# A change to a kernel

A Trainium2 kernel in Tile. Each change is traced through the code before it is run; then its result is given, and at the end why.

## The inputs

From the reference program:

~~~python
kernel_name = 'mk_gps_d2_gnn_r8_627e7e'
~~~

The reference program's inputs, by name, type and shape:

~~~text
x: float32 [1250, 512]
src: int32 [40000]
dst: int32 [40000]
edge_attr_64: float32 [40000, 64]
L0_gnn_W_l: float32 [512, 512]
L0_gnn_b_l: float32 [512]
L0_gnn_W_r: float32 [512, 512]
L0_gnn_gamma: float32 [512]
L0_gnn_beta: float32 [512]
L0_mix_W_qk: float32 [1024, 512]
L0_ffn_attn_norm_w: float32 [512]
L0_ffn_wq: float32 [512, 512]
L0_ffn_wk: float32 [512, 512]
L0_ffn_wv: float32 [512, 512]
L0_ffn_wo: float32 [512, 512]
L0_ffn_ffn_norm_w: float32 [512]
L0_ffn_router_w: float32 [512, 8]
L0_ffn_w1: float32 [8, 512, 2048]
L0_ffn_w2: float32 [8, 2048, 512]
L1_gnn_u: float32 [1, 16]
L1_gnn_W1: float32 [576, 1024]
L1_gnn_b1: float32 [1024]
L1_gnn_W2: float32 [1024, 512]
L1_gnn_b2: float32 [512]
L1_mix_w_qkv: float32 [512, 1536]
L1_mix_proj_mat: float32 [8, 64, 64]
L1_mix_w_proj: float32 [512, 512]
L1_mix_b_proj: float32 [512]
L1_ffn_router_w: float32 [512, 8]
L1_ffn_w1: float32 [8, 512, 256]
L1_ffn_b1: float32 [8, 256]
L1_ffn_w2: float32 [8, 256, 512]
L1_ffn_b2: float32 [8, 512]
~~~

## The kernel

This version passes the check below. Parts that the changes do not touch are left out, as marked.

~~~python
import contextlib
import numpy as np
import concourse.bass as bass
import concourse.tile as tile
from concourse import mybir
F32 = mybir.dt.float32
F32R = mybir.dt.float32r
F16 = mybir.dt.float16
BF16 = mybir.dt.bfloat16
I32 = mybir.dt.int32
U32 = mybir.dt.uint32
AF = mybir.ActivationFunctionType
OP = mybir.AluOpType
AX = mybir.AxisListType
PSUM = bass.MemoryType.PSUM
DRAM = bass.MemoryType.DRAM
IND = bass.IndirectOffsetOnAxis
P = 125
NT = 10
N = P * NT
D = 512
KB = D // 128
CH = ((0, 500), (500, 500), (1000, 250))
NE = 40000
EG = 80
EJ = 4
EW = 38
EH = 8
# ... lines 29 to 31 left out
BS, BT, BM = 3, 3, 1
# ... lines 33 to 39 left out
class Gps:
    def __init__(self, tc, I, out, caps0, caps1, upto=99, dump=None):
        self.tc, self.nc, self.I, self.out = tc, tc.nc, I, out
        self.caps0, self.caps1 = caps0, caps1
        self.upto, self.dump = upto, dump or {}
        self.n = 0
    def pool(self, name, bufs=1, side=None, space=None):
        kw = {} if space is None else {"space": space}
        if side is not None:
            kw["side"] = side
        if space is not DRAM:
            kw["reuse_waits"] = "tile"
        return self.tc.tile_pool(name=name, bufs=bufs, **kw)
    def nm(self, s):
        self.n += 1
        return f"{s}_{self.n}"
    def split(self, hi, lo, src, hi_eng="act", lo_eng="dve"):
        nc = self.nc
        if hi_eng == "act":
            nc.scalar.activation(hi, src, AF.Copy)
        elif hi_eng == "dve":
            nc.vector.tensor_copy(hi, src)
        else:
            nc.gpsimd.tensor_copy(hi, src)
        e = nc.vector if lo_eng == "dve" else nc.gpsimd
        e.tensor_tensor(lo, src, hi.bitcast(F32), op=OP.subtract)
# ... lines 66 to 80 left out
    def load_w(self, raw_pool, pool, src, m, tag, dma=None, lo_eng="dve", hi_eng="act", kb=KB, raw_tag="wraw"):
# ... lines 82 to 84 left out
        for k in range(kb):
            raw = raw_pool.tile([128, m], F32, tag=raw_tag, name=self.nm(raw_tag))
            (dma or nc.sync).dma_start(raw, src[:, k, :])
            self.split(hi[:, k, :], lo[:, k, :], raw, lo_eng=lo_eng, hi_eng=hi_eng)
        return hi, lo
    def mm3(self, out, terms, start=True, stop=True):
        nc = self.nc
        seq = []
        for (ah, al), (bh, bl) in terms:
            seq += [(ah, bh), (ah, bl), (al, bh)]
        for i, (a, b) in enumerate(seq):
            nc.tensor.matmul(out, a, b, start=start and i == 0, stop=stop and i == len(seq) - 1)
# ... lines 97 to 99 left out
    def emit(self):
        nc, tc = self.nc, self.tc
        with contextlib.ExitStack() as es:
# ... lines 103 to 108 left out
            for name, shape, d in (("iota", [128, EH], F32), ("tri", [P, P], BF16), ("one", [P, 128], BF16),
                                   ("caps", [128, 2, EH], F32), ("e2", [2 * EH, EH], F32), ("tok", [P, NT], F32)):
                C[name] = c.tile(shape, d, name="c" + name)
                nc.scalar.dma_start(C[name], self.I["c_" + name])
            self.rdeg = self.dram.tile([1, N], F32, name="rdeg")
            self.B = self.dram.tile([EH * N, D + 4], F32, name="B")
            self.layer0()
    def layer0(self):
        nc, tc, I = self.nc, self.tc, self.I
        keep = contextlib.ExitStack()
        with contextlib.ExitStack() as es:
            acc = self.acc = self.dram.tile([N, D], F32, name="acc")
            self.t0 = self.dram.tile([N, D], F32, name="t0d")
            with contextlib.ExitStack() as e2:
                pT = e2.enter_context(self.pool("l0t"))
                xT = self.xT = (pT.tile([128, KB, N], F32R, name="xTh"), pT.tile([128, KB, N], F32R, name="xTl"))
                right = contextlib.ExitStack()
                pN = right.enter_context(self.pool("l0n", side="right"))
                self.xN = (pN.tile([P, NT, D], F32R, name="xNh"), pN.tile([P, NT, D], F32R, name="xNl"))
                pA = right.enter_context(self.pool("l0a", side="right"))
                self.A = pA.tile([P, N * NT], F16, name="A")
                self.front(pA)
                pM = e2.enter_context(self.pool("l0m"))
                mT = (pM.tile([128, KB, N], F32R, name="mTh"), pM.tile([128, KB, N], F32R, name="mTl"))
# ... lines 133 to 136 left out
                self.edge = keep.enter_context(self.pool("edge", side="right"))
                self.at1 = es.enter_context(self.pool("at1", side="right"))
                self.prepare()
                hp = contextlib.ExitStack()
                pH = hp.enter_context(self.pool("l0h", side="right"))
                hT = pH.tile([128, KB, N], F32, name="hT")
                self.gnn0(mT, hT, Wr)
            slots = es.enter_context(self.pool("slots", bufs=12))
            U = self.pre0(hT, slots)
# ... lines 146 to 152 stand in the diff
            self.edge_general()
            self.layer1()
    def edges(self, pA, one, wk, ps):
        nc, tc, I, ident = self.nc, self.tc, self.I, self.ident
        io = self.io = pA.tile([P, P + EW * NT], F16, name="io")
        nc.scalar.dma_start(io, I["iota16"])
        ep = contextlib.ExitStack()
        tmp = ep.enter_context(self.pool("fre", side="right"))
        t = lambda s, w=P * EJ: tmp.tile([EG, w], F32, name="e" + s)
        sf, df, sh, sl, dr, ky, st = t("sf"), t("df"), t("sh"), t("sl"), t("dr"), t("ky"), t("st", 4)
        si = tmp.tile([EG, P * EJ], I32, name="si")
        di = tmp.tile([EG, P * EJ], I32, name="di")
        nc.scalar.dma_start(di, I["dst"])
        nc.scalar.dma_start(si, I["src"])
# ... lines 167 to 170 left out
        nc.vector.tensor_scalar(st[:, 0:1], st[:, 0:1], float(N - EW), None, op0=OP.min)
        nc.vector.tensor_tensor(st[:, 2:3], st[:, 1:2], st[:, 0:1], op=OP.subtract)
        nc.vector.tensor_scalar(st[:, 3:4], st[:, 0:1], float(NT), None, op0=OP.mult)
        nc.vector.tensor_scalar(dr, df, st[:, 0:1], None, op0=OP.subtract)
        nc.vector.tensor_scalar(sh, sf, 1.0 / P, -62.0 / P, op0=OP.mult, op1=OP.add)
        nc.vector.tensor_scalar(sh, sh, MAGIC, None, op0=OP.add)
        nc.vector.tensor_scalar(sh, sh, MAGIC, None, op0=OP.subtract)
        nc.vector.scalar_tensor_tensor(sl, sh, -float(P), sf, op0=OP.mult, op1=OP.add)
# ... lines 179 to 186 left out
        for v, dst in ((ky, kyT), (sl, slT), (dr, drT)):
            pt = ps.tile([P, EJ, EG], F32, tag="mm", name=self.nm("pe"))
            for j in range(EJ):
                nc.tensor.transpose(pt[:, j, :], v[:, j * P:(j + 1) * P], ident[:EG, :EG])
            nc.scalar.activation(dst, pt, AF.Copy)
        nsl = pA.tile([P, EA, EG], F32, name="nsl")
        nc.scalar.activation(nsl, slT[:, :EA, :], AF.Copy, scale=-1.0)
        nc.scalar.dma_start(self.drd, drT.rearrange("p a b -> p (a b)"))
        pb = ps.tile([1, 3, EG], F32, tag="mm", name="pb")
        for j, k in enumerate((0, 3, 2)):
            nc.tensor.transpose(pb[:, j, :], st[:, k:k + 1], ident[:EG, :EG])
        nc.vector.tensor_copy(self.baseI, pb[:, 0, :])
        nc.vector.tensor_copy(base10, pb[:, 1, :])
        nc.vector.tensor_reduce(self.span, pb[:, 2, :], AX.X, OP.max)
        ep.close()
        adds = []
        def group(g, psh):
            a = wk.tile([P, EJ, P], F16, tag="oa", bufs=4, name=self.nm("oa"))
            for j in range(EJ):
                if j < EA:
                    sq = wk.tile([P, P], F16, tag="sq", bufs=4, name=self.nm("sq"))
                    nc.scalar.activation(sq, io[:, :P], AF.Square, bias=nsl[:, j, g:g + 1])
                    nc.scalar.activation(a[:, j, :], sq, AF.Relu, scale=-1.0, bias=1.0)
# ... lines 210 to 216 left out
            with tc.issue_after(adds[-3].ins) if len(adds) > 2 else contextlib.nullcontext():
                at = nc.vector.value_load(base10[:, g:g + 1], min_val=0, max_val=(N - EW) * NT)
# ... lines 219 to 221 left out
    def front(self, pA):
        nc, tc, I = self.nc, self.tc, self.I
        A, ident, xT, xN = self.A, self.ident, self.xT, self.xN
        es = contextlib.ExitStack()
        one = es.enter_context(self.pool("fr1", bufs=1))
        wk = es.enter_context(self.pool("frw", bufs=2))
        nc.gpsimd.memset(A, 0.0)
        psm = es.enter_context(self.pool("psm", bufs=2, space=PSUM))
# ... lines 230 to 264 left out
        W = {}
# ... lines 266 to 273 left out
            k32 = wk.tile([P, D], F32, tag="k32", name=self.nm("k32"))
# ... lines 275 to 301 left out
        Q = {}
# ... lines 303 to 310 left out
            q32 = wk.tile([128, 500], F32, tag="k32", name=self.nm("q32"))[:, :n]
# ... lines 312 to 348 left out
    def neighbours(self, pA, mT):
        nc, tc, I = self.nc, self.tc, self.I
        A, xN = self.A, self.xN
        Av = A.rearrange("p (d s) -> p s d", s=NT)
        with contextlib.ExitStack() as es:
# ... lines 354 to 356 left out
            ps = es.enter_context(self.pool("psa", bufs=4, space=PSUM))
# ... lines 358 to 391 left out
    def general(self, mT, flag):
# ... lines 393 to 395 left out
        with contextlib.ExitStack() as es:
# ... lines 397 to 399 left out
            ps = es.enter_context(self.pool("psge", space=PSUM))
# ... lines 401 to 404 left out
            pb = ps.tile([P, EG], F32, tag="s", name="gpb")
# ... lines 406 to 411 left out
            W = BK * NB // NT
            acc = one.tile([P, W, NT], F32, name="gacc")
            rd = one.tile([128, W], F32, name="grd")
# ... lines 415 to 450 left out
    def gnn0(self, mT, hT, Wr):
        nc, tc, I, xT, ident = self.nc, self.tc, self.I, self.xT, self.ident
        with contextlib.ExitStack() as es:
            one = es.enter_context(self.pool("g01"))
            wk = es.enter_context(self.pool("g0w", bufs=2))
            ps = es.enter_context(self.pool("psg", bufs=6, space=PSUM))
# ... lines 457 to 484 left out
    def pre0(self, hT, slots):
        nc, tc, I, ident, acc = self.nc, self.tc, self.I, self.ident, self.acc
        U = [[slots.tile([128, 2, N], F32R, tag="s", name=f"u{k}{h}") for h in range(2)] for k in range(2)]
        with contextlib.ExitStack() as es:
            one = es.enter_context(self.pool("p01", side="right"))
            wk = es.enter_context(self.pool("p0w", bufs=2, side="right"))
            ps = es.enter_context(self.pool("psp", bufs=2, space=PSUM))
# ... lines 492 to 533 left out
        nc, I, one = self.nc, self.I, self.at1
# ... lines 535 to 543 left out
    def attention(self, U, slots):
        nc, tc, I, ident = self.nc, self.tc, self.I, self.ident
        HP, DH = 4, 64
        CW = 4 * P
        cs, pair = self.cs, self.pair
        with contextlib.ExitStack() as es:
# ... lines 550 to 554 left out
            psT = es.enter_context(self.pool("psT", bufs=BT, space=PSUM))
# ... lines 556 to 588 left out
            def scores(hp, h, i):
# ... lines 590 to 592 left out
                for c, o in enumerate(range(0, n, CW)):
                    e = min(o + CW, n)
                    w = e - o + (e - o) % 2
                    S = psS.tile([P, CW], F32, tag="S", name=self.nm("S"))
# ... lines 597 to 609 left out
                    t = wk.tile([P, CW], F32, tag="P", bufs=BP, name=self.nm("P"))
# ... lines 611 to 651 left out
            side = self.edge_sums(wk, psT)
# ... lines 653 to 662 left out
            def first(n):
# ... lines 664 to 667 left out
                if h == 0:
                    st["rs"] = [wk.tile([P, 2, DH], F32, tag="rs", bufs=3, name=self.nm("rs")) for b in range(2)]
                    st["acc"] = wk.tile([128, 2 * P], F32, tag="oa", name=self.nm("oa"))
                ps = []
# ... lines 672 to 678 left out
            for n, (hp, q, h) in enumerate(items):
# ... lines 680 to 690 left out
                if n + 1 < len(items):
                    nxt = first(n + 1)
# ... lines 693 to 702 left out
            for u in side:
                u()
            self.rt0.ranks(self.caps0, wk, psM, "m")
    def ffn0_in(self, aT, slots, wk, psM, psT, later):
        nc, I, acc = self.nc, self.I, self.acc
# ... lines 708 to 712 left out
        wo = [slots.tile([128, KB, D], F32R, tag="s", name="wo" + s) for s in "hl"]
        for k in range(KB):
            self.split(wo[0][:, k], wo[1][:, k], wraw[:, k], lo_eng="pool")
        rt = self.rt0 = Router(self, 0, I["rw0"])
        def pair(n, o):
            at = slots.tile([128, 2, KB, 2 * P], F32R, tag="s", name=self.nm("at"))
            a = aT[:, :, o * P:(o + 2) * P]
            hi = nc.scalar.activation(at[:, 0], a, AF.Copy)
            nc.gpsimd.tensor_tensor(at[:, 1], a, at.bitcast(F32)[:, 0], op=OP.subtract)
            HR = slots.tile([P, 2, 2 * D + 4], F32, tag="s", name=self.nm("H"))
            H, rows = HR[:, :, D + 4:], HR[:, :, :D + 4]
            t = slice(o * P, (o + 2) * P)
# ... lines 725 to 727 left out
            def out(k):
                pt = psT.tile([P, D], F32, tag="t", name=self.nm("wo"))
                s = slice(k * P, (k + 1) * P)
                self.mm3(pt, [((at[:, 0, hp, s], at[:, 1, hp, s]), (wo[0][:, hp], wo[1][:, hp])) for hp in range(KB)])
                h, t = H[:, k, :], slice((o + k) * P, (o + k + 1) * P)
# ... lines 733 to 735 left out
                nc.gpsimd.dma_start(acc[t, :], h, accum_op=OP.add)
# ... lines 737 to 744 left out
            later.append((n + 2, lambda: rt.turn(rows, at, psT)))
            later.append((n + 2, lambda: rt.choose(o, rows, at, wk, psM, "m")))
        return pair
    def fill(self, z, most, after):
# ... lines 749 to 751 left out
        with self.tc.issue_after(after):
            for e in range(EH):
                r = -(-most // 116)
                dst = self.B[e * N:e * N + 116 * r, :].rearrange("(p r) d -> p r d", r=r)
                nc.scalar.dma_start(dst, z.unsqueeze(1).to_broadcast([116, r, D + 4]))
    def refill(self, rows, most):
        nc = self.nc
        with self.pool("fill2") as p:
            z = p.tile([116, 4], F32, name="z2")
            nc.gpsimd.memset(z, FAR)
            for e in range(EH):
# ... lines 763 to 769 stand in the diff
        _, ers = nc.values_load_multi_w_load_instructions(rt.erI, engines=[mybir.EngineType.SP], min_val=0, max_val=EH - 1)
        with contextlib.ExitStack() as es:
            wk = es.enter_context(self.pool("mow", bufs=2))
            psY = es.enter_context(self.pool("psY", space=PSUM))
            psH = es.enter_context(self.pool("psH", bufs=2, space=PSUM))
            psT = es.enter_context(self.pool("psX", bufs=2, space=PSUM))
            def piece(src, er, f, shape, name):
                raw = wk.tile([128, fb * D], F32, tag="raw", bufs=nb + 1, name=self.nm("raw"))
                nc.sync.dma_start(raw, src[bass.ds(er * nf + f, 1)].rearrange("o p x -> (o p) x"))
                p = [wk.tile([128, fb * D], F32R, tag="w" + h, bufs=nb + 1, name=self.nm(name + h)) for h in "hl"]
                self.split(p[0], p[1], raw)
                return [q.rearrange("p (a b) -> p a b", a=shape) for q in p]
            E = {}
            def take(r):
                er, cap = ers[r], caps[r]
                d = E[r] = dict(ts=[(o, min(128, cap - o)) for o in range(0, cap, 128)], gates=[], mine=[])
                X = d["X"] = [wk.tile([128, KB, CM], F32R, tag="x" + h, bufs=nb, name=self.nm("x" + h)) for h in "hl"]
                for o, n in d["ts"]:
                    xr = wk.tile([128, D + 4], F32, tag="xr", bufs=2 * nb, name=self.nm("xr"))
                    nc.sync.dma_start(xr[:n], self.B[bass.ds(er * N + o, n), :])
                    tp = psT.tile([128, KB, 128], F32, tag="t", name=self.nm("xt"))
                    for kb in range(KB):
                        nc.tensor.transpose(tp[:, kb, :n], xr[:n, kb * 128:(kb + 1) * 128], ident[:n, :n])
                    self.split(X[0][:, :, o:o + n], X[1][:, :, o:o + n], tp[:, :, :n])
                    gt = wk.tile([128, 4], F32, tag="gt", bufs=16, name=self.nm("gt"))
                    tk = wk.tile([128, 1], I32, tag="tk", bufs=16, name=self.nm("tk"))
                    nc.vector.tensor_scalar(gt[:n, 0:1], xr[:n, D + 3:D + 4], rt.er[:n, r:r + 1], None, op0=OP.is_equal)
# ... lines 797 to 802 left out
                if bias is not None:
                    d["b"] = wk.tile([128, fb + KB], F32, tag="bt", bufs=4, name=self.nm("bt"))
                    nc.sync.dma_start(d["b"], bias[bass.ds(er, 1)].rearrange("o p x -> (o p) x"))
            def hidden(r, f):
                d, cap, X = E[r], caps[r], E[r]["X"]
                A = piece(w1, ers[r], f, KB, "w1")
                d["w2"] = d.get("w2", {})
                d["w2"][f] = piece(w2, ers[r], f, fb, "w2")
                hT = [wk.tile([128, fb, CM], F32R, tag="h" + h, name=self.nm("h" + h)) for h in "hl"]
                for b in range(fb):
                    pt = psH.tile([128, 512], F32, tag="h", name=self.nm("hp"))[:, :cap]
                    w = slice(b * 128, (b + 1) * 128)
                    self.mm3(pt, [((A[0][:, kb, w], A[1][:, kb, w]), (X[0][:, kb, :cap], X[1][:, kb, :cap])) for kb in range(KB)])
                    h32 = wk.tile([128, CM], F32, tag="h32", bufs=3, name=self.nm("h32"))[:, :cap]
                    if bias is None:
                        nc.scalar.activation(h32, pt, gelu)
                    else:
                        nc.scalar.activation(h32, pt, gelu, bias=d["b"][:, b:b + 1])
                    self.split(hT[0][:, b, :cap], hT[1][:, b, :cap], h32, hi_eng="dve")
                return hT
            def sums(r, f, hT):
                d, cap = E[r], caps[r]
                if f == 0:
                    d["Y"] = [psY.tile([128, 512], F32, tag=f"y{m}", name=self.nm("y")) for m in range(KB)]
                Bw = d["w2"].pop(f)
                for m in range(KB):
                    w = slice(m * 128, (m + 1) * 128)
                    self.mm3(d["Y"][m][:, :cap], [((Bw[0][:, b, w], Bw[1][:, b, w]), (hT[0][:, b, :cap], hT[1][:, b, :cap]))
                                                  for b in range(fb)], start=f == 0, stop=f == nf - 1)
                if f == nf - 1:
                    y32 = d["y"] = wk.tile([128, KB, CM], F32, tag="y32", bufs=nb - 1, name=self.nm("y32"))
                    for m in range(KB):
                        if bias is not None:
                            nc.scalar.activation(y32[:, m, :cap], d["Y"][m][:, :cap], AF.Identity, bias=d["b"][:, fb + m:fb + m + 1])
                        elif m % 2:
                            nc.vector.tensor_copy(y32[:, m, :cap], d["Y"][m][:, :cap])
                        else:
                            nc.scalar.activation(y32[:, m, :cap], d["Y"][m][:, :cap], AF.Copy)
            def give(r):
                d = E.pop(r)
                for (o, n), (gt, tk) in zip(d["ts"], d["gates"]):
                    tp = psT.tile([128, D], F32, tag="t", name=self.nm("yt"))
# ... lines 845 to 847 left out
                    nc.scalar.activation(yr[:n], tp[:n], AF.Copy, scale=gt[:n, 3:4])
                    s = nc.gpsimd.indirect_dma_start(out=dst, out_offset=IND(ap=tk[:n, 0:1], axis=0), in_=yr[:n], in_offset=None,
                                                     bounds_check=N - 1, oob_is_err=False, compute_op=OP.add)
                    for q in d["mine"]:
                        tc.declare_no_dep(s.ins, q.ins, reason="an expert has a token once")
                    d["mine"].append(s)
            steps = [(r, f) for r in range(EH) for f in range(nf)]
            ahead = 1 if nf > 1 else 2
            for r in range(ahead):
                take(r)
            hs = hidden(*steps[0])
            for k, (r, f) in enumerate(steps):
                if f == max(nf - 3, 0) and r + ahead < EH:
                    take(r + ahead)
# ... lines 862 to 867 stand in the diff
            give(EH - 1)
        self.overflow(rt, caps, w1, w2, nf, fb, gelu, dst, bias)
    def overflow(self, rt, caps, w1, w2, nf, fb, gelu, dst, bias):
        nc, tc, C, ident = self.nc, self.tc, self.C, self.ident
        rv = nc.values_load(rt.flag, min_val=0, max_val=1)
        K = -(-(N - min(caps)) // P)
        with contextlib.ExitStack() as es:
            es.enter_context(tc.If(rv > 0))
            one = es.enter_context(self.pool("ov1"))
            wk = es.enter_context(self.pool("ovw", bufs=2))
            ps = es.enter_context(self.pool("psov", bufs=2, space=PSUM))
# ... lines 879 to 881 left out
            nc.vector.tensor_tensor(r1, rt.rank.unsqueeze(2).to_broadcast(B3), iota.unsqueeze(1).to_broadcast(B3), op=OP.is_equal)
            nc.vector.tensor_tensor(r1, r1, C["caps"][:, rt.k, :].unsqueeze(1).to_broadcast(B3), op=OP.mult)
# ... lines 884 to 888 left out
            nc.vector.tensor_scalar(last, rt.cnt, -float(P), 0.0, op0=OP.add, op1=OP.max)
            for k in range(K):
                nc.vector.tensor_scalar(want[:, :, k], ce, float(P * k), None, op0=OP.add)
                nc.vector.tensor_tensor(at[:, :, k], want[:, :, k], last, op=OP.min)
                nc.vector.tensor_tensor(on[:, :, k], want[:, :, k], rt.cnt, op=OP.is_lt)
# ... lines 894 to 897 left out
            with tc.For_i(0, EH * K, K) as ek:
                e = ek // K
                if bias is not None:
                    bt = one.tile([128, fb + KB], F32, name="ovbt")
                    nc.sync.dma_start(bt, bias[bass.ds(e, 1)].rearrange("o p x -> (o p) x"))
                ef = one.tile([P, 1], F32, name="ovef")
                nc.vector.tensor_copy(ef, iota[:P, bass.ds(e, 1)])
                with tc.For_i(0, K, 1) as k:
                    with tc.If(load(onI, ek + k, mybir.ALL_ENGINES, 1) > 0):
                        pos = load(atI, ek + k, [mybir.EngineType.SP], N - P)
                        row = one.tile([P, D + 4], F32, name="ovrow")
                        nc.sync.dma_start(row, self.B[bass.ds(e * N + pos, P), :])
# ... lines 910 to 914 left out
                        if rt.k:
# ... lines 916 to 924 left out
                        tp = ps.tile([128, KB, P], F32, tag="t", name="ovt")
# ... lines 926 to 928 left out
                        pt = ps.tile([P, D], F32, tag="y", name="ovyp")
                        y = one.tile([128, KB, P], F32, name="ovyt")
                        for f in range(nf):
                            A, Bw = wk.tile([128, KB, fb * 128], F32, name="ovA"), wk.tile([128, fb, D], F32, name="ovB")
                            nc.sync.dma_start(flat(A), w1[bass.ds(e * nf + f, 1)].rearrange("o p x -> (o p) x"))
                            nc.sync.dma_start(flat(Bw), w2[bass.ds(e * nf + f, 1)].rearrange("o p x -> (o p) x"))
                            h = wk.tile([128, fb, P], F32, name="ovh")
                            for q in range(fb):
                                ph = ps.tile([128, P], F32, tag="h", name="ovhp")
# ... lines 938 to 943 left out
                            for mb in range(KB):
                                py = ps.tile([128, P], F32, tag="h", name="ovpy")
                                for q in range(fb):
                                    nc.tensor.matmul(py, Bw[:, q, mb * 128:(mb + 1) * 128], h[:, q, :], start=q == 0, stop=q == fb - 1)
                                if f:
                                    nc.vector.tensor_tensor(y[:, mb, :], y[:, mb, :], py, op=OP.add)
                                elif bias is None:
                                    nc.vector.tensor_copy(y[:, mb, :], py)
                                else:
                                    nc.scalar.activation(y[:, mb, :], py, AF.Identity, bias=bt[:, fb + mb:fb + mb + 1])
# ... lines 954 to 957 left out
                        nc.gpsimd.indirect_dma_start(out=dst, out_offset=IND(ap=tk[:, 0:1], axis=0), in_=yr, in_offset=None,
                                                     bounds_check=N - 1, oob_is_err=False, compute_op=OP.add)
    def edge_sums(self, wk, ps):
        nc, tc, I = self.nc, self.tc, self.I
        sT = self.sT = self.edge.tile([64, N], F32, name="sT")
# ... lines 963 to 970 left out
        def group(g):
            with tc.high_priority(-LATER):
                e = wk.tile([P, EJ, 64], F32, tag="er", bufs=3, name=self.nm("er"))
                nc.sync.dma_start(e.rearrange("p a b -> p (a b)"), I["ea"][g // 4][:, (g % 4) * EJ * 64:(g % 4 + 1) * EJ * 64])
                pt = ps.tile([64, EW], F32, tag="t", name=self.nm("ep"))
# ... lines 976 to 980 left out
                with tc.issue_after(adds[-3].ins) if len(adds) > 2 else contextlib.nullcontext():
                    at = nc.vector.value_load(self.baseI[:, g:g + 1], min_val=0, max_val=N - EW)
# ... lines 983 to 985 left out
    def edge_general(self):
        nc, tc, I, sT = self.nc, self.tc, self.I, self.sT
        rv = nc.values_load(self.eflag, min_val=0, max_val=1)
        with contextlib.ExitStack() as es:
# ... lines 990 to 992 left out
            ps = es.enter_context(self.pool("psgg", bufs=2, space=PSUM))
# ... lines 994 to 998 left out
            pb = ps.tile([P, EG], F32, tag="b", name="egpb")
            nc.tensor.matmul(pb, ones, bf, start=True, stop=True)
            da = one.tile([P, EG // 4, 4, EJ], F32, name="egda")
            for j in range(EJ):
                nc.vector.tensor_tensor(da[:, :, :, j], self.drT[:, j, :].rearrange("p (a b) -> p a b", b=4),
                                        pb.rearrange("p (a b) -> p a b", b=4), op=OP.add)
            io = one.tile([P, 250], F32, name="egio")
            nc.sync.dma_start(io, I["iota250"])
            with tc.For_i(0, EG // 4, 1) as g:
                e = wk.tile([P, 16, 64], F32, name="ege")
                nc.sync.dma_start(e.rearrange("p a b -> p (a b)"), I["ea"][bass.ds(g, 1)].rearrange("o p x -> (o p) x"))
                dc = wk.tile([P, 1, 16], F32, name="egdc")
                nc.vector.tensor_copy(dc, da[:, bass.ds(g, 1), :, :].rearrange("p o a b -> p o (a b)"))
                for b in range(5):
                    dr = wk.tile([P, 16], F32, name="egdr")
                    nc.vector.tensor_scalar(dr, dc[:, 0, :], float(250 * b), None, op0=OP.subtract)
                    pt = ps.tile([64, 250], F32, tag="e", name="egp")
                    for j in range(16):
                        oh = wk.tile([P, 250], F32, name="egoh")
                        nc.vector.tensor_scalar(oh, io, dr[:, j:j + 1], None, op0=OP.is_equal)
# ... lines 1019 to 1029 stand in the diff
            pst = es.enter_context(self.pool("l1t", bufs=2, space=PSUM))
            kvp = contextlib.ExitStack()
            psk = kvp.enter_context(self.pool("l1k", space=PSUM))
            n_ = self.nm
            slot = lambda shape, d=F32R: sl.tile(shape, d, tag="s", name=n_("s"))
            raw = lambda: wk.tile([128, D], F32, tag="raw", name=n_("raw"))
            def weight(src, kb, m):
                per = 2048 // m
                hi, lo = [], []
                for k in range(kb):
                    if k % per == 0:
                        a, b = slot([128, per, m]), slot([128, per, m])
                    for o in range(0, m, D):
                        r = raw()
                        nc.sync.dma_start(r, src[:, k, o:o + D])
                        self.split(a[:, k % per, o:o + D], b[:, k % per, o:o + D], r)
# ... lines 1046 to 1069 stand in the diff
                rd = wk.tile([64, 500], F32, tag="xs", bufs=4, name=n_("rd"))[:, :n]
                nc.sync.dma_start(rd, self.rdeg[:, o:o + n].to_broadcast([64, n]))
                nc.vector.tensor_tensor(rd, self.sT[:, o:o + n], rd, op=OP.mult)
                self.split(S[0][:, o:o + n], S[1][:, o:o + n], rd)
            xT = [big.tile([128, KB, N], F32R, name="x1T" + s) for s in "hl"]
            br = big.tile([P, D], F32, name="br")
            b2 = wk.tile([P, D + 4], F32, tag="row", name="b2r")[:, :D]
            nc.sync.dma_start(br, I["b2"].to_broadcast([P, D]))
            nc.sync.dma_start(b2, I["bp"].to_broadcast([P, D]))
            nc.gpsimd.tensor_tensor(br, br, b2, op=OP.add)
            xs = {}
            mv = big.tile([P, NT, 2], F32, name="mv1")
            b1 = big.tile([128, 8], F32, name="b1")
            nc.sync.dma_start(b1, I["b1"])
            for o in range(0, NT, 2):
                for i in range(o, o + 2):
                    xs[i] = wk.tile([P, D], F32, tag="xs", bufs=4, name=n_("xs"))
                    nc.sync.dma_start(xs[i], acc[i * P:(i + 1) * P, :])
                    s6 = wk.tile([P, 6], F32, tag="s6", name=n_("s6"))
# ... lines 1089 to 1091 left out
                for i in range(o, o + 2):
                    t = slice(i * P, (i + 1) * P)
                    xn = wk.tile([P, D + 4], F32, tag="row", name=n_("xn"))[:, :D]
                    nc.vector.tensor_scalar(xn, xs[i], mv[:, i, 0:1], rs[:, i - o:i - o + 1], op0=OP.subtract, op1=OP.mult)
                    pt = pst.tile([128, KB, P], F32, tag="t", name=n_("xt"))
                    for kb in range(KB):
                        nc.tensor.transpose(pt[:, kb, :], xn[:, kb * 128:(kb + 1) * 128], ident[:P, :P])
                    self.split(xT[0][:, :, t], xT[1][:, :, t], pt)
                    nc.gpsimd.tensor_tensor(xn, xn, br, op=OP.add)
                    nc.gpsimd.tensor_tensor(xs[i], xs[i], xn, op=OP.add)
                    nc.scalar.dma_start(acc[t, :], xs[i])
            def elu(out, s, shape):
                e = wk.tile(shape, F32, tag="e1", name=n_("e1"))
# ... lines 1105 to 1109 left out
            for i in range(NT):
                t = slice(i * P, (i + 1) * P)
                xt = [(xT[0][:, kb, t], xT[1][:, kb, t]) for kb in range(KB)]
                pk = psm.tile([P, D], F32, tag="m", name=n_("pk"))
                self.mm3(pk, list(zip(xt, wkp)))
                k32 = wk.tile([P, D], F32, tag="k32", name=n_("k32"))
                elu(k32, pk, [P, D])
                sk, sv = slot([P, 2, D]), slot([P, 2, KB, PW])
                kk, vv = [sk[:, k, :] for k in range(2)], [sv[:, k] for k in range(2)]
                self.split(kk[0], kk[1], k32)
                pv = psm.tile([P, KB, 128], F32, tag="m", name=n_("pv"))
                self.mm3(pv.rearrange("p a b -> p (a b)"), list(zip(xt, wv)))
                nc.gpsimd.memset(vv[0].bitcast(F32)[:, :, 128:], 1.0)
                nc.gpsimd.memset(vv[1].bitcast(F32)[:, :, 128:], 0.0)
                self.split(vv[0][:, :, :128], vv[1][:, :, :128], pv)
                for p in range(KB):
                    c = slice(p * 128, (p + 1) * 128)
                    self.mm3(KV[p // 2][:, p % 2, :], [((kk[0][:, c], kk[1][:, c]), (vv[0][:, p, :], vv[1][:, p, :]))],
                             start=i == 0 and p % 2 == 0, stop=i == NT - 1 and p % 2 == 1)
            kvb = [big.tile([128, KB, PW], F32R, name="kvb" + s) for s in "hl"]
            for k in range(2):
                nc.gpsimd.memset(kvb[k].bitcast(F32), 0.0)
            for p in range(KB):
                for h in range(2):
                    r = slice(h * 64, (h + 1) * 64)
                    for c in (r, slice(128 + h, 129 + h)):
                        self.split(kvb[0][r, p, c], kvb[1][r, p, c], KV[p // 2][r, p % 2, c])
            kvp.close()
            W1 = weight(I["w1"], KB, 1024)
            W1e = slot([64, 2, 1024])
            for k in range(2):
                r, c = raw()[:64], slice(k * D, (k + 1) * D)
                nc.sync.dma_start(r, I["w1e"][:, 0, c])
                self.split(W1e[:, 0, c], W1e[:, 1, c], r)
            W2 = weight(I["w2"], 8, D)
            for o, n in CH:
                h1 = [[slot([128, KB, 500]) for k in range(2)] for s in range(2)]
                for m in range(8):
                    w = slice(m * 128, (m + 1) * 128)
                    pt = psm.tile([128, 500], F32, tag="m", name=n_("h1"))[:, :n]
                    self.mm3(pt, [((W1[kb][0][:, w], W1[kb][1][:, w]), (xT[0][:, kb, o:o + n], xT[1][:, kb, o:o + n]))
                                  for kb in range(KB)] + [((W1e[:, 0, w], W1e[:, 1, w]), (S[0][:, o:o + n], S[1][:, o:o + n]))])
                    h32 = wk.tile([128, 500], F32, tag="k32", name=n_("h32"))[:, :n]
                    nc.scalar.activation(h32, pt, AF.Relu, bias=b1[:, m:m + 1])
                    self.split(h1[0][m // 4][:, m % 4, :n], h1[1][m // 4][:, m % 4, :n], h32, hi_eng="dve")
                for i in range(o // P, (o + n) // P):
                    t = slice(i * P - o, (i + 1) * P - o)
                    pt = psm.tile([P, D], F32, tag="m", name=n_("y1"))
                    self.mm3(pt, [((h1[0][m // 4][:, m % 4, t], h1[1][m // 4][:, m % 4, t]), W2[m]) for m in range(8)])
                    r = wk.tile([P, D], F32, tag="xs", bufs=4, name=n_("xs"))
# ... lines 1160 to 1166 stand in the diff
            Q, O, R = {}, {}, {}
            def feature(c, m):
                o, n = CH[c]
                if m == 0:
                    Q[c] = [slot([128, KB, 500]) for k in range(2)]
                w = slice(m * 128, (m + 1) * 128)
                pt = psm.tile([128, 500], F32, tag="m", name=n_("qp"))[:, :n]
                self.mm3(pt, [((wqp[kb][0][:, w], wqp[kb][1][:, w]), (xT[0][:, kb, o:o + n], xT[1][:, kb, o:o + n]))
                              for kb in range(KB)])
                q32 = wk.tile([128, 500], F32, tag="k32", name=n_("q32"))[:, :n]
                elu(q32, pt, [128, n])
                self.split(Q[c][0][:, m, :n], Q[c][1][:, m, :n], q32)
            def values(i):
                c = i // 4
                q, t = Q[c], slice((i % 4) * P, (i % 4 + 1) * P)
                o32 = O[i] = wk.tile([P, 8, 64], F32, tag="o32", bufs=3, name=n_("o32"))
                for k in range(2):
                    pt = psq.tile([P, 2, PW], F32, tag="o", name=n_("on"))
                    for p in (2 * k, 2 * k + 1):
                        self.mm3(pt[:, p % 2, :], [((q[0][:, p, t], q[1][:, p, t]), (kvb[0][:, p, :], kvb[1][:, p, :]))])
                    z = wk.tile([P, 2, 2], F32, tag="z", name=n_("z"))
                    nc.vector.reciprocal(z, pt[:, :, 128:])
                    nc.vector.tensor_tensor(o32[:, 4 * k:4 * k + 4, :].rearrange("p (a b) c -> p a b c", b=2),
                                            pt[:, :, :128].rearrange("p a (b c) -> p a b c", b=2),
                                            z.unsqueeze(3).to_broadcast([P, 2, 2, 64]), op=OP.mult)
            def project(i):
                pt = pst.tile([128, KB, P], F32, tag="t", name=n_("ot"))
                of = O.pop(i).rearrange("p a b -> p (a b)")
                for kb in range(KB):
                    nc.tensor.transpose(pt[:, kb, :], of[:, kb * 128:(kb + 1) * 128], ident[:P, :P])
                so = slot([128, 2, KB, P])
                self.split(so[:, 0], so[:, 1], pt)
                pt = psm.tile([P, D], F32, tag="m", name=n_("pp"))
                self.mm3(pt, [((so[:, 0, kb, :], so[:, 1, kb, :]), wp[kb]) for kb in range(KB)])
                x3 = xs[i] = wk.tile([P, D], F32, tag="xs", bufs=4, name=n_("xs"))
                nc.sync.dma_start(x3, acc[i * P:(i + 1) * P, :])
# ... lines 1203 to 1206 left out
                s6 = wk.tile([P, 6], F32, tag="s6", name=n_("s6"))
                nc.vector.bn_stats(s6, x3)
                if i % 2 == 0:
                    R[i] = wk.tile([P, 2, 2], F32, tag="mv2", name=n_("mv2"))
                nc.vector.bn_aggr(R[i - i % 2][:, i % 2, :], s6)
            def norm(b):
                mv2 = R.pop(b)
                rs = self.rsqrt(wk, mv2[:, :, 1], 1.0, 1e-5, 2)
                rows, uT = slot([P, 2, D + 4], F32), slot([128, 2, KB, 2 * P])
                for i in (b, b + 1):
                    nc.vector.tensor_scalar(rows[:, i - b, :D], xs[i], mv2[:, i - b, 0:1], rs[:, i - b:i - b + 1], op0=OP.subtract,
                                            op1=OP.mult)
                rt.turn(rows, uT, pst)
                rt.choose(b, rows, uT, wk, psm, "m")
# ... lines 1221 to 1233 left out
            rt.ranks(self.caps1, wk, psm, "m")
        self.moe(rt, self.caps1, I["moe1w1"], I["moe1w2"], 1, 2, AF.Gelu_apprx_tanh, self.out, bias=I["moe1b"])
class Router:
    def __init__(self, g, k, rw):
        nc, c, name = g.nc, g.const, f"r{k}"
        self.g, self.k = g, k
        t = lambda s, shape, d=F32: c.tile(shape, d, tag="rt" + s, name=name + s)
        self.w = t("w", [128, KB, 2 * EH], F32R)
        raw = t("raw", [128, KB, EH])
        nc.sync.dma_start(raw, rw)
        g.split(self.w[:, :, :EH], self.w[:, :, EH:], raw)
        self.acc = [t(f"acc{k}", [P, EH], BF16) for k in range(2)]
        nc.vector.memset(self.acc[0], 0.0)
# ... lines 1247 to 1252 left out
    def turn(self, rows, uT, psT):
        g, nc = self.g, self.g.nc
        for k in range(2):
            tp = psT.tile([128, KB, P], F32, tag="t", name=g.nm("rtp"))
# ... lines 1257 to 1263 left out
        for kb in range(KB):
# ... lines 1265 to 1276 left out
        ix, gt, at, ri = t("ix", [P, 2, 2]), t("gt", [P, 2, 2]), t("at", [P, 2, 2]), t("ri", [P, 2, 2], I32)
# ... lines 1278 to 1294 left out
        nc.vector.scalar_tensor_tensor(ri, ix, float(N), at, op0=OP.mult, op1=OP.add)
# ... lines 1296 to 1311 left out
    def ranks(self, caps, wk, ps1, pg="o"):
# ... lines 1313 to 1332 left out
        nc.vector.tensor_tensor(cr, cr, C["caps"][:, self.k, :], op=OP.is_gt)
# ... lines 1334 to 1337 left out
def layout(inputs):
# ... lines 1339 to 1365 left out
    w1 = f["L1_gnn_W1"]
# ... lines 1367 to 1391 left out
def kernel(**inputs):
# ... lines 1393 to 1396 left out
    I = {k: nc.dram_tensor("in_" + k, a.shape, mybir.dt.from_np(a.dtype), kind="ExternalInput").ap() for k, a in arrays.items()}
# ... lines 1398 to 1402 left out
~~~

## The check

Each version is built for the chip and then run in the instruction-level simulator with its race detector on. The run must end, and the outputs must be finite and agree with the reference within bounds. A version can fail by a data race, a semaphore race, a deadlock, NaN or inf, wrong values, a read of memory that it has not written, or a refusal by the build. The simulator fills memory that was never written with NaN and refuses most reads of bytes that still belong to an earlier tile. Tile gives a tile its slot at its first write; tiles of one tag take their slots in the order in which the code first writes them, while other ready work may be reordered; a deadlock over slots is found when the kernel is built.

## Change 1, to the kernel above

~~~diff
--- before.py
+++ after.py
@@ -146,7 +146,15 @@
             hp.close()
             self.attention(U, slots)
         with keep:
-            self.moe(self.rt0, self.caps0, I["moe0w1"], I["moe0w2"], 4, 4, AF.Gelu, self.acc[:, :])
+            early = keep.enter_context(self.pool("early"))
+            self.pbs = [early.tile([128, KB, 128], F32R, name="pb" + s) for s in "hl"]
+            wkp = [early.tile([128, KB, D], F32R, name="wkp" + s) for s in "hl"]
+            self.wkt, self.wkp = wkp, [(wkp[0][:, kb, :], wkp[1][:, kb, :]) for kb in range(KB)]
+            def side(wk, ps):
+                self.features(wk)
+                t = lambda s, m, d: lambda: wk.tile([128, m, D], d, tag="fo" + s, bufs=2, name=self.nm("fo" + s))
+                self.fold(I["l1k"], wkp, ps, "t", lambda: t("r", 1, F32)()[:, 0, :], t("s", 2, F32R))
+            self.moe(self.rt0, self.caps0, I["moe0w1"], I["moe0w2"], 4, 4, AF.Gelu, self.acc[:, :], side=side)
             if "x2" in self.dump:
                 nc.sync.dma_start(self.dump["x2"], self.acc)
             self.refill(self.B, max(self.caps1))
@@ -763,7 +771,7 @@
                 r = -(-most // 116)
                 dst = self.B[e * N:e * N + 116 * r, D:].rearrange("(p r) d -> p r d", r=r)
                 nc.scalar.dma_start(dst, z.unsqueeze(1).to_broadcast([116, r, 4]))
-    def moe(self, rt, caps, w1, w2, nf, fb, gelu, dst, bias=None):
+    def moe(self, rt, caps, w1, w2, nf, fb, gelu, dst, bias=None, side=None):
         nc, tc, ident = self.nc, self.tc, self.ident
         CM = max(caps)
         nb = 2 if nf > 1 else 3
@@ -862,6 +870,8 @@
                 cur = hs
                 if k + 1 < len(steps):
                     hs = hidden(*steps[k + 1])
+                if side and k == 0:
+                    side(wk, psT)
                 sums(r, f, cur)
                 if f == 0 and r:
                     give(r - 1)
@@ -1019,11 +1029,30 @@
                         nc.tensor.matmul(pt, e[:, j, :], oh, start=j == 0, stop=j == 15)
                     w = sT[:, b * 250:(b + 1) * 250]
                     nc.vector.tensor_tensor(w, w, pt, op=OP.add)
+    def features(self, wk):
+        nc, pbs = self.nc, self.pbs
+        pb = wk.tile([128, KB, 128], F32, tag="pb", bufs=1, name="pb")
+        nc.gpsimd.memset(pb, 0.0)
+        for h in range(2):
+            nc.sync.dma_start(pb[h * 64:(h + 1) * 64, :, h * 64:(h + 1) * 64], self.I["proj"][h])
+        self.split(pbs[0], pbs[1], pb)
+    def fold(self, src, out, ps, tag, raw, parts):
+        nc, pbs = self.nc, self.pbs
+        for p in range(KB):
+            r, w = raw(), parts()
+            nc.sync.dma_start(r, src[:, p, :])
+            w = [w[:, k, :] for k in range(2)]
+            self.split(w[0], w[1], r, lo_eng="pool")
+            pt = ps.tile([128, KB, 128], F32, tag=tag, name=self.nm("fo"))
+            for kb in range(KB):
+                c = slice(kb * 128, (kb + 1) * 128)
+                self.mm3(pt[:, kb, :], [((w[0][:, c], w[1][:, c]), (pbs[0][:, p, :], pbs[1][:, p, :]))])
+            self.split(out[0][:, :, p * 128:(p + 1) * 128], out[1][:, :, p * 128:(p + 1) * 128], pt)
     def layer1(self):
         nc, tc, I, ident, acc = self.nc, self.tc, self.I, self.ident, self.acc
         with contextlib.ExitStack() as es:
             big = es.enter_context(self.pool("l1"))
-            sl = es.enter_context(self.pool("l1s", bufs=13))
+            sl = es.enter_context(self.pool("l1s", bufs=11))
             self.big = big
             wk = es.enter_context(self.pool("l1w", bufs=2))
             psm = es.enter_context(self.pool("l1m", bufs=4, space=PSUM))
@@ -1046,24 +1075,7 @@
                     hi.append(a[:, k % per, :])
                     lo.append(b[:, k % per, :])
                 return list(zip(hi, lo))
-            pb = big.tile([128, KB, 128], F32, name="pb")
-            nc.gpsimd.memset(pb, 0.0)
-            for h in range(2):
-                nc.sync.dma_start(pb[h * 64:(h + 1) * 64, :, h * 64:(h + 1) * 64], I["proj"][h])
-            pbs = [big.tile([128, KB, 128], F32R, name="pb" + s) for s in "hl"]
-            self.split(pbs[0], pbs[1], pb)
-            def fold(src):
-                w = weight(src, KB, D)
-                out = [slot([128, KB, D]) for k in range(2)]
-                for kb in range(KB):
-                    pt = psm.tile([128, KB, 128], F32, tag="m", name=n_("fo"))
-                    c = slice(kb * 128, (kb + 1) * 128)
-                    for p in range(KB):
-                        self.mm3(pt[:, p, :], [((w[p][0][:, c], w[p][1][:, c]), (pbs[0][:, p, :], pbs[1][:, p, :]))])
-                    v = pt.rearrange("p a b -> p (a b)")
-                    self.split(out[0][:, kb, :], out[1][:, kb, :], v)
-                return [(out[0][:, kb, :], out[1][:, kb, :]) for kb in range(KB)]
-            wkp = fold(I["l1k"])
+            wkp = self.wkp
             wv = weight(I["l1v"], KB, D)
             S = [big.tile([64, N], F32R, name="S" + s) for s in "hl"]
             for o, n in CH:
@@ -1160,7 +1172,8 @@
                     nc.sync.dma_start(r, acc[i * P:(i + 1) * P, :])
                     nc.vector.tensor_tensor(r, pt, r, op=OP.add)
                     nc.scalar.dma_start(acc[i * P:(i + 1) * P, :], r)
-            wqp = fold(I["l1q"])
+            self.fold(I["l1q"], self.wkt, psm, "m", raw, lambda: slot([128, 2, D]))
+            wqp = wkp
             wp = weight(I["wp"], KB, D)
             rt = self.rt1 = Router(self, 1, I["rw1"])
             psq = es.enter_context(self.pool("l1q", bufs=2, space=PSUM))
~~~

### Trace

1. The hunks in order.
- `layer0`: opens pool `early` inside `keep`, with `pbs` (two [128,4,128] F32R) and `wkp` (two [128,4,512] F32R). It sets `self.wkt` and `self.wkp`, defines `side`, and passes it to the first `moe`.
- `moe` signature: gains `side=None`.
- `moe` step loop: `side(wk, psT)` at k == 0, after `hidden` of step 1 and before `sums` of step 0. It adds tags `pb`, `for`, `fos` in `wk` and uses tag `t` of `psX`.
- New `features` and `fold`; pool `l1s` goes from 13 buffers to 11.
- `layer1`: the local `pb`, `pbs`, `fold` go and `wkp = self.wkp` replaces the call.
- `layer1`, later: the query fold writes into `self.wkt`, and `wqp = wkp`.

2. Does anyone write `pbs` before it is read? `features` does `memset(pb, 0.0)`, two DMAs into the diagonal blocks, then `self.split(pbs[0], pbs[1], pb)`. `fold` follows in the same `side`. `side` is called at k == 0, and step (0,0) always exists. The memset and the DMAs overlap, which Tile orders as write after write. Every byte of `pb` is covered by the memset, so nothing unwritten reaches `split`.

3. Does the new `fold` compute the same matrix? The removed code put `w[p][:, c].T @ pbs[:, p, :]` into `pt[:, p, :]` for fixed kb, then copied to `out[:, kb, :]`, so columns p*128 to p*128+127 of row block kb hold that product. The new code fixes p, puts the product for kb into `pt[:, kb, :]`, and copies to `out[..][:, :, p * 128:(p + 1) * 128]`. For p=0, kb=0 and for p=3, kb=2 the block lands at the same place. Shapes: `out` slice [128, 4, 128] against `pt` [128, 4, 128]. The values are the same.

4. Are the PSUM groups in `fold` sound? `pt` is 4*128*4 = 2048 bytes, one bank. Each `mm3` has start on its first of three matmuls and stop on the third. The four groups run one after another in disjoint columns. The PSUM page says a `first_mm` clears the bits of the whole bank but not the data. Group kb=1 clears the bits of kb=0 only after that sum is complete, and nothing adds to it later. The data stands.

5. Operand legality. `self.split(w[0], w[1], r, lo_eng="pool")` has SBUF operands only, so GpSimd is allowed. The split out of `pt` keeps the defaults, ScalarE for hi and VectorE for lo, both of which may read PSUM. The VectorE subtract takes one PSUM input and one SBUF input. The shape from `t("r", 1, F32)()[:, 0, :]` is [128, 512], matching `src[:, p, :]`.

6. Can `side` block in `moe`? `psX` has 2 buffers; the users of tag `t` are `take`, `give` and `fold`, each evacuated at once. Per p, `for` and `fos` take one tile each from two slots, released by the split and by the matmuls of that p. `pb` has one slot and only one tile. `hs` and `cur` hold both `hh` slots, but `side` touches no `h` tag. No cycle here.

7. Space in `moe`: `early` adds 4096 + 16384 = 20480 bytes, and `pb`, `for`, `fos` add 2048 + 4096 + 8192. The caps are not printed, so the total cannot be formed. In layer 1 the change is +20480 for `early`, −2*8192 for the slots, −6144 for `pb` and `pbs`: a net −2048 bytes. That side fits.

8. Is the write of the query fold into `wkt` ordered after the key matmuls? The readers of `wkp` are the `self.mm3(pk, list(zip(xt, wkp)))` of ten token tiles. The write is later in program order on the same tiles, and Tile tracks write after read. `wqp = wkp` is a list of slices of the same `wkt`, read after the fold. This closes.

9. The slot count, with 11. The first layer-1 phase: `wv = weight(I["l1v"], KB, D)` has per = 2048 // 512 = 4, so one pair, 2 slots. Each trip of the token loop takes `sk` and `sv`: 2 more per trip. With 11 slots, 9 remain for those, and each is released after its matmuls. `wkp` no longer holds slots. This phase runs.

10. The next phase, by hand. `W1 = weight(I["w1"], KB, 1024)`: per = 2048 // 1024 = 2, new pairs at k=0 and k=2, so 4 slots. `W1e = slot([64, 2, 1024])`: 1 slot, total 5. `W2 = weight(I["w2"], 8, D)`: per = 4, new pairs at k=0 and k=4, so 4 slots, total 9. Then for each chunk `h1 = [[slot([128, KB, 500]) for k in range(2)] for s in range(2)]`: 4 slots. The sum is 13, exactly the old `bufs=13`.

11. Can any of the nine weight slots be released before chunk 0 finishes? `W1` and `W1e` are read in the `h1` matmuls of every m in every chunk: chunk 0, (500, 500) and (1000, 250). `W2[m]` for m 0 to 7 is read in every `y1` group, also in all three chunks. A tile's release depends on all its accessors, so these nine stay until the last chunk.

12. Can the four `h1` tiles share fewer slots? They get slots at first write. In chunk 0, m=0 writes `h1[0][0]` and `h1[1][0]`, which are slots 10 and 11. For m=1 to 3 the same tiles are written. At m=4, `h1[0][4 // 4]` is first written and asks for a twelfth slot. `h1[0][0]` and `h1[1][0]` are released only after the `y1` matmuls of all three chunk-local uses, `self.mm3(pt, [... for m in range(8)])`, i.e. four token tiles. Each of those groups also reads `h1[0][1]` and `h1[1][1]`, the very tiles that cannot be placed. The earlier `wv`, `sk` and `sv` slots are already counted as free.

13. So at m=4 the split wants a slot, all 11 are held, and every holder has a reader behind that split: the four `W1` tiles and `W1e` by chunks 1 and 2, the four `W2` tiles by `y1`, the two `h1` tiles by `y1`. This is a cycle over slots. No reordering of ready work helps. The two slots cut from `l1s` would have paid for `wkp`, but in the old code `wkp` did not coexist with the feed-forward phase at its peak: its slots were released after the key loop and reused there.

14. The phase after it, briefly: the query fold takes one slot per p, `wp` 2, `Q` 2 per chunk, plus `so`, `rows`, `uT`. Its demand looks lower than 11, though lines 1221 to 1233 are left out. It is not reached.

15. Weighing. The fold, the PSUM groups, the operands and the ordering all close. The one open point is the space of `moe` with about 34 KB more, whose total the printed lines do not give; that would be a build refusal. The slot shortage, 13 live tiles against 11 slots at chunk 0, m=4, holds on every schedule. The forecast is a deadlock over the slots of tag `s` in pool `l1s`, found when the kernel is built.

Verdict before the run: it deadlocks (chance of passing: 3 in 100).

### Result

The version deadlocked.

~~~text
DeadlockException: Deadlock detected!
Tile xs_3538_21789 (needed by I-21790, InstDMACopy from kernel.py::1172) is waiting for a slot of tag 'xs' of pool 'l1w' (bufs=4); all of that tag's slots are held by xs_3510_21509, xs_3512_21538, xs_3514_21567, xs_3516_21596.
Tile raw_3575_22142 (needed by I-22144, InstDMACopy from kernel.py::1043) is waiting for a slot of tag 'raw' of pool 'l1w' (bufs=2); all of that tag's slots are held by raw_3569_22102, raw_3572_22122.
Tile s_3490_21321 (needed by I-21422, InstTensorCopy from kernel.py::61) is waiting for a slot of tag 's' of pool 'l1s' (bufs=11); all of that tag's slots are held by s_3462_21239, s_3463_21240, s_3468_21257, s_3469_21258, s_3474_21275, s_3477_21284, s_3478_21285, s_3483_21302, s_3484_21303, s_3489_21320, s_3491_21322.
Tile h32_3506_21460 (needed by I-21461, InstActivation from kernel.py::1165) is waiting for a slot of tag 'k32' of pool 'l1w' (bufs=2); all of that tag's slots are held by h32_3502_21420, h32_3504_21440.
Tile y1_3513_21542 (needed by I-21543, InstMatmult from kernel.py::96) is waiting for a slot of tag 'm' of pool 'l1m' (bufs=4); all of that tag's slots are held by h1_3505_21444, h1_3507_21464, y1_3509_21484, y1_3511_21513.
If the tiles on a line above must be live at the same time, raise bufs= for their tag or give some of them another tag.
  line 1412, in kernel: with tile.TileContext(nc, schedule_with_timeline_sim=True) as tc:
~~~

## Trying a fix

Steps 10 to 13 found it. Tile s_3490 is h1[0][1]; the eleven holders are nine W1, W1e and W2 tiles plus s_3489 and s_3491. Two 8192-byte homes are needed; self.wkt idles between the key loop and query fold, whereas bufs=13 would add 16384 bytes.

~~~diff
--- before.py
+++ after.py
@@ -1156,5 +1156,5 @@
             W2 = weight(I["w2"], 8, D)
             for o, n in CH:
-                h1 = [[slot([128, KB, 500]) for k in range(2)] for s in range(2)]
+                h1 = [[slot([128, KB, 500]), self.wkt[s]] for s in range(2)]
                 for m in range(8):
                     w = slice(m * 128, (m + 1) * 128)
~~~

The feed-forward phase then holds 4 + 1 + 4 + 2 = 11 slots, the count of bufs=11. Rewrites of self.wkt follow the key matmuls and each earlier chunk's y1 matmuls in program order, and the query fold comes after them, so Tile orders them. The patch adds no bytes. The query phase keeps 11 usable slots, as before the change. What stays open is the space in moe, and left-out lines there; that risk looks moderate. Chance of passing: 87 in 100.

The patched version passed the check.

The run confirms the cure: with the `h1[0][1]` and `h1[1][1]` halves in `self.wkt`, 11 slots suffice and the space left open in `moe` fits. The patched version was not run on a chip. The fold, `early` and `bufs=11` all stay. It makes one order stricter: `self.wkt` is in use until the last `y1` matmuls, so the writes of the query fold wait for them. Restoring `bufs=13` would add 16384 bytes; no run tested its space.

## Why change 1 failed

All tiles of tag `s` in pool `l1s` share its slots, and a tile keeps its slot until its last access. The message shows the shared slots and their holders; the release after the last access is Tile's rule. Before the change, 13 slots covered the feed-forward peak exactly. The folded key weights that moved to `early` were not live in that phase, so their move freed nothing there.

On a chip. The build stops while the instructions are being ordered, so no program exists and nothing reaches a chip.

The trace in hindsight. The forecast was right, and steps 10 to 13 decided it. Step 12 is false in "all three chunk-local uses": chunk 0 has four token tiles, each with a `y1` group, as the same sentence then says. Step 14 rests partly on left-out lines, and its "It is not reached" is too strong: raw_3575 is needed by the load at line 1043, in `fold`, and raw_3569 and raw_3572, numbered after all the feed-forward weight and `h1` tiles, are earlier loads of that query fold which already hold slots. Only its loads got ahead; its splits stand behind the stalled tag `s`. Step 15 left the space of `moe` open; the patched version leaves `early` and the `side` tiles as they are and passed, so they fit, and the fold's values hold in the simulator.

To carry over. When a change lowers `bufs` because some tiles moved to another pool, recount the live tiles of that tag in every phase, above all in the phase where the moved tiles were already dead.
